# A change to a kernel

A Trainium2 kernel in Tile for eight cores. Each change is traced through the code before it is run; then its result is given, and at the end why.

## The inputs

From the reference program:

~~~python
kernel_name = 'mk_adj_resnorm_d2_adj_256_42c066'
~~~

The reference program's inputs, by name, type and shape, before any split over the cores:

~~~text
x: bfloat16 [16, 1024, 256]
adj: bfloat16 [16, 1024, 1024]
L0_gnn_W: bfloat16 [256, 256]
L0_gnn_a1: bfloat16 [256]
L0_gnn_a2: bfloat16 [256]
L0_gnn_g1: bfloat16 [1024]
L0_gnn_b1: bfloat16 [1024]
L0_gnn_g2: bfloat16 [1024]
L0_gnn_b2: bfloat16 [1024]
L0_gnn_g3: bfloat16 [256]
L0_gnn_b3: bfloat16 [256]
L1_gnn_W: bfloat16 [4, 256, 256]
L1_gnn_w1: bfloat16 [4, 256]
L1_gnn_b1: bfloat16 [4]
L1_gnn_w2: bfloat16 [4, 256]
L1_gnn_b2: bfloat16 [4]
L1_gnn_alpha: bfloat16 [4]
L1_gnn_bias: bfloat16 [4, 256]
~~~

## The kernel

This version passes the check below. Parts that the changes do not touch are left out, as marked.

~~~python
import concourse.bass as bass
import concourse.tile as tile
from concourse import mybir
from concourse.kernels.custom_comms.operand import get_peer_info
from concourse.libnrt import PhysicalAddress, logical_to_physical_core_id
from concourse.masks import make_identity
AF = mybir.ActivationFunctionType
OP = mybir.AluOpType
BF = mybir.dt.bfloat16
F32 = mybir.dt.float32
AX = mybir.AxisListType
N = 1024
NB = 2
NT = 8
F = 256
H = 4
EPS = 1e-5
BIG = 1e13
F1MAX = 36.0
def input_shard_spec():
    return {}
def exact_path(tc, ins, out, sv):
    nc = tc.nc
    V, G, S, T = nc.vector, nc.gpsimd, nc.scalar, nc.tensor
    MUL, ADD, SUB, MAX, MIN = OP.mult, OP.add, OP.subtract, OP.max, OP.min
    x, adj = ins["x"], ins["adj"]
    hd = nc.dram_tensor("hd", [16, N, F], F32)
    with tc.sbuf_pool(name="fc", bufs=1) as fc, tc.sbuf_pool(name="fw", bufs=2) as fw, tc.psum_pool(name="fp_", bufs=2) as fp:
        idb = fc.tile([128, 128], BF, name="idb")
        make_identity(nc, idb[:])
        idf = fc.tile([128, 128], F32, name="idf")
        V.tensor_copy(idf[:], idb[:])
        onf = fc.tile([128, 128], F32, name="onf")
        V.memset(onf[:], 1.0)
        mh = fc.tile([128, F], F32, name="mh")
        V.memset(mh[:], -0.5)
        def rowvec(nm, ap, n):
            t = fc.tile([128, n], BF, name=nm)
            nc.sync.dma_start(out=t[:], in_=ap.partition_broadcast(128))
            f = fc.tile([128, n], F32, name=nm + "f")
            V.tensor_copy(f[:], t[:])
            return f
# ... lines 43 to 52 left out
        om = fc.tile([128, H], F32, name="fom")
        V.tensor_scalar(om[:], al[:], -1.0, 1.0, MUL, ADD)
        W0 = fc.tile([128, 2, F], BF, name="fW0")
        nc.sync.dma_start(out=W0[:], in_=ins["L0_gnn_W"].rearrange("(ob p) f -> p ob f", p=128))
        W0T = fc.tile([128, 2, F], BF, name="fW0T")
        for kb in range(2):
            for ob in range(2):
                pt = fp.tile([128, 128], BF, name="ptb")
                T.transpose(pt[:], W0[:, ob, kb * 128 : (kb + 1) * 128], idb[:])
                V.tensor_copy(W0T[:, kb, ob * 128 : (ob + 1) * 128], pt[:])
        W1b = fc.tile([128, 2, H, F], BF, name="fW1b")
        W1 = fc.tile([128, 2, H, F], F32, name="fW1")
# ... lines 65 to 67 left out
        acc3 = fc.tile([128, 2, F], F32, name="acc3")
        V.memset(acc3[:], 0.0)
        def spread(dst, col):
            for q in range(2):
                pb = fp.tile([128, 512], F32, name="ps512")
                for k in range(4):
                    j = q * 4 + k
                    T.matmul(pb[:, k * 128 : (k + 1) * 128], col[:, j : j + 1].to_broadcast([128, 128]), idf[:], start=True, stop=True, skip_group_check=True)
                V.tensor_copy(dst[:, q * 512 : (q + 1) * 512], pb[:])
        sB = fc.tile([128, N], F32, name="sB")
        AB = fc.tile([128, N], F32, name="AB")
        DB = fc.tile([128, N], F32, name="DB")
# ... lines 80 to 82 left out
        def softmax_exp(dst, src):
            m = fw.tile([128, 2], F32, name="fm_")
            V.tensor_reduce(m[:, 0:1], src, AX.X, MAX)
            V.tensor_scalar(m[:, 0:1], m[:, 0:1], -1.0, None, MUL)
            S.activation(dst, src, AF.Exp, bias=m[:, 0:1])
            V.tensor_reduce(m[:, 1:2], dst, AX.X, ADD)
            V.reciprocal(m[:, 1:2], m[:, 1:2])
            return m[:, 1:2]
        def apply_rows(p, rhs):
            pT = fw.tile([128, NT, 128], F32, name="pT", bufs=1)
            for q in range(2):
                pb = fp.tile([128, 512], F32, name="ps512")
                for k in range(4):
                    j = q * 4 + k
                    T.transpose(pb[:, k * 128 : (k + 1) * 128], p[:, j * 128 : (j + 1) * 128], idf[:])
                V.tensor_copy(pT[:, q * 4 : q * 4 + 4, :].rearrange("p a b -> p (a b)"), pb[:])
            o = fp.tile([128, F], F32, name="po")
            for j in range(NT):
                T.matmul(o[:], pT[:, j, :], rhs[:, j, :], start=j == 0, stop=j == NT - 1)
            return o
        def elu(dst, u):
            e = fw.tile([128, F], F32, name="fe")
            V.tensor_scalar(e[:], u, 0.0, None, MIN)
            S.activation(e[:], e[:], AF.Exp)
            V.tensor_scalar(e[:], e[:], -1.0, None, ADD)
            V.tensor_tensor(dst, e[:], u, MAX)
        def layernorm(dst, v):
            st = fw.tile([128, 6], F32, name="fst")
            mv = fw.tile([128, 2], F32, name="fmv")
            V.bn_stats(st[:], v)
            V.bn_aggr(mv[:], st[:])
            V.tensor_scalar(mv[:, 1:2], mv[:, 1:2], EPS, None, ADD)
            G.tensor_tensor(mv[:, 1:2], mv[:, 1:2], mh[:, 0:1], OP.pow)
            V.tensor_scalar(dst, v, mv[:, 0:1], mv[:, 1:2], SUB, MUL)
        def rowdot(dst, a, w):
            t = fw.tile([128, F], F32, name="fdot")
            V.tensor_tensor(t[:], a, w, MUL)
            V.tensor_reduce(dst, t[:], AX.X, ADD)
        with tc.For_i(0, 16, 1) as b:
            xb = fw.tile([128, NT, F], BF, name="fxb", bufs=1)
            nc.sync.dma_start(out=xb[:], in_=x[bass.ds(b, 1)][0].rearrange("(t p) f -> p t f", p=128))
            ab = fw.tile([128, NT, N], BF, name="fab", bufs=1)
            nc.sync.dma_start(out=ab[:], in_=adj[bass.ds(b, 1)][0].rearrange("(t p) m -> p t m", p=128))
            xT = fw.tile([128, 2, N], BF, name="fxT", bufs=1)
            for t in range(NT):
                for kb in range(2):
                    pt = fp.tile([128, 128], BF, name="ptb")
                    T.transpose(pt[:], xb[:, t, kb * 128 : (kb + 1) * 128], idb[:])
                    V.tensor_copy(xT[:, kb, t * 128 : (t + 1) * 128], pt[:])
            Wh = fw.tile([128, NT, F], F32, name="fWh", bufs=1)
            ec = fw.tile([128, 2, NT], F32, name="fec")
            for t in range(NT):
                o = fp.tile([128, F], F32, name="po")
# ... lines 136 to 140 left out
            cc = fw.tile([128, NT], F32, name="fcc")
# ... lines 142 to 144 left out
            cB = fw.tile([128, N], F32, name="cB", bufs=1)
            spread(cB, cc)
            for t in range(NT):
                z = fw.tile([128, N], F32, name="fz")
                y = fw.tile([128, N], F32, name="fy")
# ... lines 150 to 156 left out
                hr = fw.tile([128, F], F32, name="fhr")
# ... lines 158 to 160 left out
                h2 = fw.tile([128, F], F32, name="fh2")
                V.tensor_tensor(h2[:], hr[:], hr[:], MUL)
                V.tensor_tensor(acc3[:, 1, :], acc3[:, 1, :], h2[:], ADD)
        tot = fp.tile([128, 512], F32, name="ps512")
        T.matmul(tot[:], onf[:], acc3[:].rearrange("p a b -> p (a b)"), start=True, stop=True)
        m3 = fc.tile([128, 2, F], F32, name="m3")
        s3 = fc.tile([128, 2, F], F32, name="s3_")
        V.tensor_scalar(m3[:].rearrange("p a b -> p (a b)"), tot[:], 1.0 / (16 * N), None, MUL)
        V.tensor_tensor(s3[:, 0, :], m3[:, 0, :], m3[:, 0, :], MUL)
        V.tensor_tensor(s3[:, 0, :], m3[:, 1, :], s3[:, 0, :], SUB)
        V.tensor_scalar(s3[:, 0, :], s3[:, 0, :], 0.0, EPS, MAX, ADD)
        G.tensor_tensor(s3[:, 0, :], s3[:, 0, :], mh[:], OP.pow)
        V.tensor_tensor(s3[:, 0, :], s3[:, 0, :], g3[:], MUL)
        V.tensor_tensor(s3[:, 1, :], s3[:, 0, :], m3[:, 0, :], MUL)
        V.tensor_tensor(s3[:, 1, :], b3[:], s3[:, 1, :], SUB)
        with tc.For_i(0, 16, 1) as b:
            xb = fw.tile([128, NT, F], BF, name="fxb", bufs=1)
            nc.sync.dma_start(out=xb[:], in_=x[bass.ds(b, 1)][0].rearrange("(t p) f -> p t f", p=128))
            ab = fw.tile([128, NT, N], BF, name="fab", bufs=1)
            nc.sync.dma_start(out=ab[:], in_=adj[bass.ds(b, 1)][0].rearrange("(t p) m -> p t m", p=128))
            hh = fc.tile([128, NT, F], F32, name="fhh")
            nc.sync.dma_start(out=hh[:], in_=hd[bass.ds(b, 1)][0].rearrange("(t p) f -> p t f", p=128))
            x1 = fc.tile([128, NT, F], F32, name="fx1")
            x1T = fc.tile([128, 2, N], F32, name="fx1T")
            acc = fc.tile([128, NT, F], F32, name="facc")
            V.memset(acc[:], 0.0)
            for t in range(NT):
                u = fw.tile([128, F], F32, name="fu")
                V.tensor_tensor(u[:], hh[:, t, :], s3[:, 0, :], MUL)
                V.tensor_tensor(u[:], u[:], s3[:, 1, :], ADD)
                v = fw.tile([128, F], F32, name="fv_")
# ... lines 192 to 194 left out
                pb = fp.tile([128, 512], F32, name="ps512")
# ... lines 196 to 198 left out
            for h in range(H):
                hs = slice(h * F, (h + 1) * F)
                ft = fc.tile([128, NT, F], F32, name="fft")
                fcx = fw.tile([128, 2, NT], F32, name="fcx")
                for t in range(NT):
                    o = fp.tile([128, F], F32, name="po")
# ... lines 205 to 211 left out
                f2B = fw.tile([128, N], F32, name="cB", bufs=1)
                spread(f2B, fcx[:, 1, :])
                for t in range(NT):
                    z = fw.tile([128, N], F32, name="fz")
                    y = fw.tile([128, N], F32, name="fy")
                    c = fw.tile([128, 1], F32, name="fcs")
# ... lines 218 to 224 left out
                    c2 = fw.tile([128, 1], F32, name="fcs2")
# ... lines 226 to 229 left out
                    u = fw.tile([128, F], F32, name="fu")
                    V.tensor_tensor(u[:], o[:], bi[:, hs], ADD)
                    V.tensor_tensor(u[:], u[:], x1[:, t, :], ADD)
                    v = fw.tile([128, F], F32, name="fv_")
                    elu(v[:], u[:])
                    V.tensor_tensor(acc[:, t, :], acc[:, t, :], v[:], ADD)
            ob = fw.tile([128, NT, F], BF, name="fob", bufs=1)
            for t in range(NT):
                v = fw.tile([128, F], F32, name="fv_")
# ... lines 239 to 241 left out
def kernel(tc, ins, outs):
    nc = tc.nc
    GRP = [list(range(8))]
    x, adj, out = ins["x"], ins["adj"], outs[0]
    import contextlib
    with contextlib.ExitStack() as outer, contextlib.ExitStack() as ctx:
# ... lines 248 to 252 left out
        l0p = l0.enter_context(tc.sbuf_pool(name="l0p", bufs=1, side="left"))
# ... lines 254 to 256 left out
        ET = mybir.EngineType
        V, G, S, T = nc.vector, nc.gpsimd, nc.scalar, nc.tensor
        MUL, ADD, SUB, MAX, MIN = OP.mult, OP.add, OP.subtract, OP.max, OP.min
        pid = nc.sync.partition_id()
        first = [pid == 0, nc.scalar.partition_id() == 0]
        def mine(ap, b):
            return ap[bass.ds(pid * 2 + b, 1)]
        xT = l0p.tile([128, 2, NB, N], BF, name="xT", tag="xT")
        aT = l0p.tile([128, 4], BF, name="aT")
        W0 = l0p.tile([128, 2, F], BF, name="W0")
# ... lines 267 to 273 left out
        prm = l0p.tile([128, 128], BF, name="prm")
        V.memset(prm[:], 0.0)
        r0 = 0
        for nm in ("L0_gnn_g1", "L0_gnn_b1", "L0_gnn_g2", "L0_gnn_b2", "L0_gnn_g3", "L0_gnn_b3"):
            n = 8 if nm[-1] in "12" else 2
            G.dma_start(out=prm[r0 : r0 + n, :], in_=ins[nm].rearrange("(r c) -> r c", c=128))
            r0 += n
        adjT = big.tile([128, NB, NT, N], BF, name="adjT")
        xn = l0b.tile([128, NB * NT, F], BF, name="xn")
        W1 = cst.tile([128, 2, H, F], BF, name="W1")
        w12 = l0p.tile([128, 2, H, F], BF, name="w12")
        hb = l0p.tile([128, 3, H], BF, name="hb")
        bias = cst.tile([128, H, F], BF, name="bias")
        def late_loads():
            q = nc.sync
            for h in range(H):
                q.dma_start(out=W1[:, :, h, :], in_=ins["L1_gnn_W"][h].rearrange("(kb p) o -> p kb o", p=128))
            for k, nm in enumerate(("L1_gnn_w1", "L1_gnn_w2")):
                q.dma_start(out=w12[:, k], in_=ins[nm].rearrange("h o -> (h o)").partition_broadcast(128).rearrange("p (h o) -> p h o", h=H))
            for k, nm in enumerate(("L1_gnn_alpha", "L1_gnn_b1", "L1_gnn_b2")):
                q.dma_start(out=hb[:, k], in_=ins[nm][:].partition_broadcast(128))
            q.dma_start(out=bias[:], in_=ins["L1_gnn_bias"].rearrange("h o -> (h o)").partition_broadcast(128).rearrange("p (h o) -> p h o", h=H))
            for b in range(NB):
                q.dma_start(out=xn[:, b * NT : (b + 1) * NT, :], in_=mine(x, b)[0].rearrange("(t p) f -> p t f", p=128))
        def load_adj(b):
            for jb in range(NT):
                nc.sync.dma_start_transpose(out=adjT[:, b, jb, :], in_=mine(adj, b)[0, :, jb * 128 : (jb + 1) * 128])
        ident = cst.tile([128, 128], BF, name="ident")
        make_identity(nc, ident[:])
        ones = cst.tile([128, 128], BF, name="ones")
        V.memset(ones[:], 1.0)
        mhalf = cst.tile([128, 16], F32, name="mhalf")
        V.memset(mhalf[:], -0.5)
        neg1 = cst.tile([128, 1], F32, name="neg1")
        V.memset(neg1[:], -1.0)
        identf = cst.tile([128, 128], F32, name="identf")
        V.tensor_copy(identf[:], ident[:])
        onesf = cst.tile([128, 128], F32, name="onesf")
        V.memset(onesf[:], 1.0)
        E3 = l0p.tile([128, NB * NT, 3], BF, name="E3")
        V.memset(E3[:, :, 0:1], 1.0)
        T3 = l0p.tile([128, NT, NB, 3], F32, name="T3")
        V.memset(T3[:, :, :, 0:1], float(N))
        def rsqrt(out_ap, in_ap, tmp):
            V.tensor_scalar(tmp, in_ap, EPS, None, ADD)
            G.tensor_tensor(out_ap, tmp, mhalf[:, 0 : in_ap.shape[-1]], OP.pow)
        def last(ap, n):
            if len(ap.shape) == 2:
                return ap.rearrange("p (t o) -> p t o", o=1).to_broadcast([ap.shape[0], ap.shape[1], n])
            return ap.rearrange("p t (b o) -> p t b o", o=1).to_broadcast([ap.shape[0], ap.shape[1], ap.shape[2], n])
        rc1 = l0p.tile([128, 8, 17], F32, name="rc1")
        rc2 = l0p.tile([128, 8, 16], F32, name="rc2")
        rc3 = l0p.tile([128, 8, 4], F32, name="rc3")
# ... lines 327 to 329 left out
        def ready(rc):
            cm = tc.collective(replica_groups=GRP, shared_outs=[rc], sems=1)
            cur.append((cm, cm.__enter__()))
        def exchange(rc, pay):
            cm, cc = cur.pop()
            cc.remote_dma_broadcast_einops(rc, pay, remote_sem=cc.sems[0], repeat="R p f -> S p R f")
            cc.wait_inc(cc.sems[0], 16, acquire=[rc])
            cm.__exit__(None, None, None)
        prmT = keep.tile([128, 36], F32, name="prmT")
        g1c, b1c, g2c, b2c = (prmT[:, 8 * k : 8 * k + 8] for k in range(4))
        g3c, b3c = prmT[:, 32:34], prmT[:, 34:36]
        v = l0p.tile([128, 2, 2], F32, name="v")
        vb = l0p.tile([128, 2, 128], BF, name="vb")
        v12 = l0p.tile([128, 2, 2], BF, name="v12")
        W0T = l0p.tile([128, 2, F], BF, name="W0T")
        Wh = l0p.tile([128, NB * NT, F], BF, name="Wh")
        eij = l0p.tile([128, NB * NT, 2], F32, name="eij")
# ... lines 347 to 349 left out
        ebc = pe.tile([128, NB, N], F32, name="ebc")
        ejp = pe.tile([128, NB * NT, 2], F32, name="ejp")
        vp = pe.tile([128, 2, 2], F32, name="vp", tag="m")
# ... lines 353 to 359 left out
        st = l0p.tile([128, NB, 2, 6], F32, name="st")
        mv = l0p.tile([128, NB, 2], F32, name="mv")
        esb = l0p.tile([128, NB, N], BF, name="esb")
        g = l0p.tile([128, NB, NT], F32, name="g")
        wtp = pe.tile([128, 2, F], BF, name="wtp", tag="tb0")
        for kb in range(2):
            for ob in range(2):
                T.transpose(wtp[:, kb, ob * 128 : (ob + 1) * 128], W0[:, ob, kb * 128 : (kb + 1) * 128], ident[:])
        S.copy(W0T[:], wtp[:])
        for b in range(NB):
# ... lines 370 to 373 left out
            for jb in range(NT):
                for kb in range(2):
                    T.matmul(ejp[:, b * NT + jb, :], xT[:, kb, b, jb * 128 : (jb + 1) * 128], v12[:, kb, :], start=b == 0 and jb == 0 and kb == 0, stop=kb == 1, skip_group_check=True)
            V.bn_aggr(mv[:, b, :], st[:, b])
            V.tensor_scalar(g[:, b, :], ejp[:, b * NT : (b + 1) * NT, 1], mv[:, b, 0:1], None, ADD)
        ready(rc1[:])
        pay1 = l0p.tile([128, 17], F32, name="pay1")
        g2s = l0p.tile([128, NB, NT], F32, name="g2s")
# ... lines 382 to 388 left out
        pt = pe.tile([128, 128], BF, name="pt", tag="m")
        T.transpose(pt[:], prm[:], ident[:])
        V.tensor_copy(prmT[:], pt[:, 0:36])
        V.tensor_copy(eij[:], ejp[:])
# ... lines 393 to 396 left out
        T2 = l0p.tile([128, NB, 2], F32, name="T2")
# ... lines 398 to 400 left out
        V.tensor_scalar(T2[:, :, 1:2], T2[:, :, 1:2], float(N), None, MUL)
        V.tensor_copy(T3[:, :, :, 1:3], T2[:].rearrange("p (o b) c -> p o b c", o=1).to_broadcast([128, NT, NB, 2]))
        S.copy(esb[:, 1, :], ebc[:, 1, :])
        for t2 in range(NT):
            wp = pe.tile([128, 2, F], F32, name="wp", tag=f"tb{t2 % 2}")
            for k in range(2):
                t = t2 * 2 + k
                b, jb = divmod(t, NT)
                for kb in range(2):
                    T.matmul(wp[:, k, :], xT[:, kb, b, jb * 128 : (jb + 1) * 128], W0T[:, kb, :], start=k == 0 and kb == 0, stop=kb == 1, skip_group_check=True)
            S.copy(Wh[:, t2 * 2 : t2 * 2 + 2, :], wp[:])
        s1 = keep.tile([128, 17], F32, name="s1")
        V.tensor_reduce(s1[:], rc1[:].rearrange("p r f -> p f r"), AX.X, ADD)
        V.tensor_scalar(s1[:], s1[:], 1.0 / 16, None, MUL)
        var1 = l0p.tile([128, 8], F32, name="var1")
        tmp8 = l0p.tile([128, 8], F32, name="tmp8")
        sj = keep.tile([128, 8], F32, name="sj")
        cj = l0p.tile([128, NT, NB], F32, name="cj")
        V.tensor_tensor(tmp8[:], s1[:, 0:8], s1[:, 0:8], MUL)
        V.tensor_tensor(var1[:], s1[:, 8:16], tmp8[:], SUB)
        V.tensor_scalar(var1[:], var1[:], s1[:, 16:17], 0.0, ADD, MAX)
        rsqrt(sj[:], var1[:], tmp8[:])
        V.tensor_tensor(cj[:], ej, last(s1[:, 0:8], NB), SUB)
        V.tensor_tensor(sj[:], sj[:], g1c, MUL)
        V.tensor_tensor(cj[:], cj[:], last(sj[:], NB), MUL)
        ss = l0p.tile([128, 8], F32, name="ss")
# ... lines 427 to 429 left out
        rs = l0p.tile([128, 8], F32, name="rs")
        th = l0p.tile([128, NT, NB], F32, name="th")
        thb = l0p.tile([128, NT, NB], BF, name="thb")
# ... lines 433 to 436 left out
        for b in range(NB):
            tbs.append(wk.tile([128, N], BF, name="tbs", tag="tbs"))
            for q in range(2):
                tb = pe.tile([128, 512], F32, name="tb", tag=f"tb{q}")
                for k in range(4):
                    jb = q * 4 + k
                    T.matmul(tb[:, k * 128 : (k + 1) * 128], thb[:, jb, b : b + 1].to_broadcast([128, 128]), ident[:], start=True, stop=True, skip_group_check=True)
                S.copy(tbs[b][:, q * 512 : (q + 1) * 512], tb[:])
        s2j = l0p.tile([128, 8], F32, name="s2j")
        c2 = l0p.tile([128, NT, NB], F32, name="c2")
        V.tensor_scalar(s2j[:], sj[:], 0.2, None, MUL)
        V.tensor_scalar(c2[:], cj[:], 0.2, None, MUL)
        L = big.tile([128, NB, NT, N], BF, name="L")
        zts = {}
        zz = Pp.tile([128, NT, N], BF, name="P")
        def lz(k):
            b, jb = divmod(k, NT)
            zts[k] = zz[:, k, :] if k < 8 else wk.tile([128, N], BF, name="zt", tag="zt", bufs=3)
            S.activation(zts[k][:], esb[:, b, :], AF.Identity, bias=c2[:, jb, b : b + 1], scale=s2j[:, jb : jb + 1])
        def lzp(k):
            b, jb = divmod(k, NT)
            zts[k] = wk.tile([128, N], BF, name="zt", tag="zt", bufs=3)
            G.tensor_scalar(zts[k][:], L[:, b, jb, :], 0.2, 0.0, MUL, ADD)
        def lz1(k, eng):
            b, jb = divmod(k, NT)
            eng.tensor_scalar(L[:, b, jb, :], esb[:, b, :], sj[:, jb : jb + 1], cj[:, jb, b : b + 1], MUL, ADD)
        def lmax(k):
            b, jb = divmod(k, NT)
            V.tensor_tensor(L[:, b, jb, :], L[:, b, jb, :], zts[k][:], MAX)
        pos = l0p.tile([128, 3, 8], F32, name="pos")
        CL = l0p.tile([128, NT, NB, 2], F32, name="CL")
        CQ = l0p.tile([128, NT, NB, 3], F32, name="CQ")
        KT = l0p.tile([128, NT, NB, 3], F32, name="KT")
        K2 = l0p.tile([128, 2, NT], F32, name="K2")
        scj = l0p.tile([128, NT, NB], F32, name="scj")
# ... lines 472 to 481 left out
        Sp = pe.tile([128, NT, NB, 3], F32, name="Sp", tag="m")
        npool = 0
        for b in range(NB):
            for ib in range(NT):
                t = b * NT + ib
                M = wk.tile([128, N], BF, name="M", tag="M", bufs=3)
                V.tensor_scalar(M[:], tbs[b][:], eij[:, t, 0:1], None, OP.is_lt)
                for jb in range(NT):
                    T.matmul(Sp[:, jb, b, :], M[:, jb * 128 : (jb + 1) * 128], E3[:, t, :], start=ib == 0 and jb == 0 and b == 0, stop=ib == NT - 1, skip_group_check=True)
                if b == 0 and ib == 0:
                    V.tensor_tensor(KT[:, :, :, 0:2], CL[:], T3[:, :, :, 0:2], MUL)
# ... lines 493 to 505 left out
        pay2 = l0p.tile([128, 2, NT], F32, name="pay2")
# ... lines 507 to 519 left out
        s2 = l0p.tile([128, 2, NT], F32, name="s2")
        V.tensor_reduce(s2[:].rearrange("p s t -> p (s t)"), rc2[:].rearrange("p r f -> p f r"), AX.X, ADD)
        Aj = keep.tile([128, NT], F32, name="Aj")
        Dj = keep.tile([128, NT], F32, name="Dj")
        t8b = l0p.tile([128, NT], F32, name="t8b")
        t8c = l0p.tile([128, NT], F32, name="t8c")
        V.tensor_scalar(s2[:, 0, :], s2[:, 0, :], 1.0 / (5 * 16 * N), None, MUL)
        V.tensor_tensor(t8b[:], s2[:, 0, :], s2[:, 0, :], MUL)
        V.scalar_tensor_tensor(t8b[:], s2[:, 1, :], 1.0 / (25 * 16 * N), t8b[:], MUL, SUB)
        V.tensor_scalar(t8b[:], t8b[:], 0.0, None, MAX)
        rsqrt(Aj[:], t8b[:], t8c[:])
# ... lines 531 to 536 left out
        V.tensor_tensor(Dj[:], Aj[:], s2[:, 0, :], MUL)
        V.tensor_tensor(Dj[:], b2c, Dj[:], SUB)
        pe_ctx.__exit__(None, None, None)
        h0 = l0b.tile([128, NB * NT, F], BF, name="h0")
        h0s = l0p.tile([128, NB * NT, F], BF, name="h0s", tag="xT")
        rden0 = l0p.tile([128, NB * NT], F32, name="rden0")
        emp = cst.tile([128, NB * NT], F32, name="emp")
        fm = cst.tile([128, 35], F32, name="fm")
        pay3 = l0p.tile([128, 4], F32, name="pay3")
        hbf = cst.tile([128, 3, H], F32, name="hbf")
        oma = cst.tile([128, H], F32, name="oma")
        b12 = cst.tile([128, 1, H], F32, name="b12")
        wf = l0p.tile([128, 2, 2, H], F32, name="wf")
        wf12 = cst.tile([128, 2, 2, H], BF, name="wf12")
        W1a = cst.tile([128, 2, H, F], BF, name="W1a")
        pa_ctx = tc.psum_pool(name="pa", bufs=1)
        pa = pa_ctx.__enter__()
        dps = pa.tile([128, NB * NT], F32, name="dps")
        nps = [pa.tile([128, 2, F], F32, name=f"n{k}") for k in range(7)]
        def evac(b, k, bank):
            sl = slice(b * NT + 2 * k, b * NT + 2 * k + 2)
            if b == 0 or k % 2 == 0:
                V.tensor_tensor(h0[:, sl, :], bank[:], last(rden0[:, sl], F), MUL)
            else:
                for q in range(2):
                    S.activation(h0[:, b * NT + 2 * k + q, :], bank[:, q, :], AF.Copy, scale=rden0[:, b * NT + 2 * k + q : b * NT + 2 * k + q + 1])
        def sq(b, k):
            sl = slice(b * NT + 2 * k, b * NT + 2 * k + 2)
            (V if b else G).tensor_tensor(h0s[:, sl, :], h0[:, sl, :], h0[:, sl, :], MUL)
        extra = []
        for kb in range(2):
# ... lines 568 to 570 left out
        scr = l0p.tile([128, F], BF, name="scr")
        def do_E(b):
            for jb in range(NT):
                S.activation(L[:, b, jb, :], adjT[:, b, jb, :], AF.Exp)
        def do_extra(n):
            for _ in range(n):
                if extra:
                    kb, q, h = extra.pop(0)
                    V.scalar_tensor_tensor(scr[:], W1[:, kb, h, :], 1.0, w12[:, q, h, :], MUL, MUL, accum_out=wf[:, kb, q, h : h + 1])
        V.tensor_copy(hbf[:], hb[:])
        V.tensor_scalar(oma[:], hbf[:, 0], -1.0, 1.0, MUL, ADD)
        V.tensor_tensor(b12[:, 0], hbf[:, 1], hbf[:, 2], ADD)
        for kb in range(2):
            for h in range(H):
                G.tensor_scalar(W1a[:, kb, h, :], W1[:, kb, h, :], hbf[:, 0, h : h + 1], 0.0, MUL, ADD)
        bankmap = ([0, 1, 2, 3], [4, 5, 6, 0])
        rest = list(range(3, 16))
        for b in range(NB):
            U = Pp.tile([128, NT, N], BF, name="P")
            if b == 1:
                banks = nps[4:7] + [pa.tile([128, 2, F], F32, name="n0")]
            else:
                banks = nps[0:4]
            for jb in range(NT):
                Y = L[:, b, jb, :]
# ... lines 596 to 600 left out
                if b == 1:
                    do_extra(2 if jb >= 4 else 1)
                for ib in range(NT):
                    T.matmul(dps[:, b * NT + ib : b * NT + ib + 1], Y[:, ib * 128 : (ib + 1) * 128], ones[:, 0:1], start=jb == 0 and ib == 0 and b == 0, stop=jb == NT - 1, skip_group_check=True)
                for ib in range(NT):
                    T.matmul(banks[ib // 2][:, ib % 2, :], U[:, jb, ib * 128 : (ib + 1) * 128], Wh[:, b * NT + jb, :], start=jb == 0 and ib % 2 == 0, stop=jb == NT - 1, skip_group_check=True)
            if b == 1:
                ready(rc3[:])
            bsl = slice(b * NT, (b + 1) * NT)
            V.reciprocal(rden0[:, bsl], dps[:, bsl])
            if b == 0:
                for k in range(4):
                    evac(b, k, banks[k])
                    sq(b, k)
            else:
                do_E(0)
                for k in (0, 2, 1, 3):
# ... lines 618 to 620 left out
        sps = pa.tile([128, 4], F32, name="sps", tag="n1")
        for t in range(NB * NT):
            for q in range(4):
                src = (h0, h0s)[q // 2]
                T.matmul(sps[:, q : q + 1], src[:, t, (q % 2) * 128 : (q % 2 + 1) * 128], ones[:, 0:1], start=t == 0 and q == 0, stop=t == NB * NT - 1, skip_group_check=True)
        V.tensor_copy(pay3[:], sps[:])
        exchange(rc3[:], pay3[:])
        do_E(1)
        do_extra(4)
        dgp = pa.tile([128, NB * NT], F32, name="dgp", tag="n2")
        for t in range(NB * NT):
            b, ib = divmod(t, NT)
            for jb in range(NT):
                T.matmul(dgp[:, t : t + 1], adjT[:, b, jb, ib * 128 : (ib + 1) * 128], ones[:, 0:1], start=t == 0 and jb == 0, stop=jb == NT - 1, skip_group_check=True)
        V.tensor_copy(wf12[:], wf[:])
        s3 = l0p.tile([128, 4], F32, name="s3")
        V.tensor_reduce(s3[:], rc3[:].rearrange("p r f -> p f r"), AX.X, ADD)
        V.tensor_scalar(s3[:], s3[:], 1.0 / (16 * N), None, MUL)
        t4 = l0p.tile([128, 2], F32, name="t4")
        t4b = l0p.tile([128, 2], F32, name="t4b")
        scsh = l0p.tile([128, 4], F32, name="scsh")
        V.tensor_tensor(t4[:], s3[:, 0:2], s3[:, 0:2], MUL)
        V.tensor_tensor(t4[:], s3[:, 2:4], t4[:], SUB)
        V.tensor_scalar(t4[:], t4[:], 0.0, None, MAX)
        rsqrt(scsh[:, 0:2], t4[:], t4b[:])
        V.tensor_tensor(scsh[:, 0:2], scsh[:, 0:2], g3c, MUL)
        V.tensor_tensor(t4[:], scsh[:, 0:2], s3[:, 0:2], MUL)
        V.scalar_tensor_tensor(scsh[:, 2:4], b3c, 1.0, t4[:], ADD, SUB)
        bc3 = l0b.tile([128, 2, F], BF, name="bc3")
        bp = pa.tile([128, 512], F32, name="bp", tag="n5")
        for q in range(4):
            T.matmul(bp[:, q * 128 : (q + 1) * 128], scsh[:, q : q + 1].to_broadcast([128, 128]), identf[:], start=True, stop=True, skip_group_check=True)
        S.copy(bc3[:].rearrange("p s f -> p (s f)"), bp[:])
        V.tensor_scalar(emp[:], dgp[:], 0.0, None, OP.is_equal)
        V.tensor_tensor(fm[:, 0:16], rden0[:], dps[:], MAX)
        pa_ctx.__exit__(None, None, None)
        man.close()
        l0.close()
# ... lines 659 to 661 left out
        x1f = big.tile([128, F + NB * NT * F], BF, name="x1")
        x1 = x1f[:, F:].rearrange("p (t f) -> p t f", f=F)
        G.memset(x1f[:, 0:F], 0.0)
        x1T = big.tile([128, 2, NB, N], BF, name="x1T")
        lnst = cst.tile([128, NB * NT, 6], F32, name="lnst")
        lnmv = cst.tile([128, NB * NT, 2], F32, name="lnmv")
        rstd = cst.tile([128, NB * NT], F32, name="rstd")
        rtmp = cst.tile([128, NB * NT], F32, name="rtmp")
        nmr = cst.tile([128, NB * NT], F32, name="nmr")
        us, as_, vs = {}, {}, {}
        def ln_a(grp):
            ts_ = slice(grp * 4, grp * 4 + 4)
            us[grp] = u = wk.tile([128, 4, F], BF, name="u0", tag="tbs")
            V.tensor_tensor(u[:], h0[:, ts_, :], bc3[:, 0:1, :].to_broadcast([128, 4, F]), MUL)
            V.tensor_tensor(u[:], u[:], bc3[:, 1:2, :].to_broadcast([128, 4, F]), ADD)
            as_[grp] = a = wk.tile([128, 4, F], BF, name="a0", tag="M", bufs=3)
            S.activation(a[:], u[:], AF.Exp, bias=neg1[:])
        def ln_b(grp):
            ts_ = slice(grp * 4, grp * 4 + 4)
            u, a = us[grp], as_[grp]
            V.tensor_scalar(a[:], a[:], 1.0, None, MIN)
            V.tensor_tensor(u[:], u[:], a[:], MAX)
            vs[grp] = vv = wk.tile([128, 4, F], BF, name="vv", tag="zt", bufs=3)
            V.tensor_tensor(vv[:], u[:], xn[:, ts_, :], ADD)
            for k in range(4):
                t = grp * 4 + k
                V.bn_stats(lnst[:, t, :], vv[:, k, :])
            for k in range(4):
                t = grp * 4 + k
                V.bn_aggr(lnmv[:, t, :], lnst[:, t, :])
            V.tensor_scalar(rtmp[:, ts_], lnmv[:, ts_, 1], EPS, None, ADD)
            G.tensor_tensor(rstd[:, ts_], rtmp[:, ts_], mhalf[:, 0:4], OP.pow)
        def ln_c(grp):
            vv = vs[grp]
            ts_ = slice(grp * 4, grp * 4 + 4)
            if grp >= 2:
                V.scalar_tensor_tensor(nmr[:, ts_], lnmv[:, ts_, 0], -1.0, rstd[:, ts_], MUL, MUL)
            for k in range(4):
                t = grp * 4 + k
                if grp < 2 and k % 2:
                    V.tensor_scalar(x1[:, t, :], vv[:, k, :], lnmv[:, t, 0:1], rstd[:, t : t + 1], SUB, MUL)
                    continue
                if grp < 2:
                    V.scalar_tensor_tensor(nmr[:, t : t + 1], lnmv[:, t, 0:1], -1.0, rstd[:, t : t + 1], MUL, MUL)
                S.activation(x1[:, t, :], vv[:, k, :], AF.Identity, bias=nmr[:, t : t + 1], scale=rstd[:, t : t + 1])
            tp = lp.tile([128, 2, 512], BF, name="tp", tag="g")
            for k in range(4):
                t = grp * 4 + k
                for kb in range(2):
                    T.transpose(tp[:, kb, k * 128 : (k + 1) * 128], x1[:, t, kb * 128 : (kb + 1) * 128], ident[:])
            b, ih = divmod(grp, 2)
            S.copy(x1T[:, :, b, ih * 512 : (ih + 1) * 512], tp[:])
        r12 = cst.tile([128, NB * NT, 2, H], F32, name="r12")
        rdE = cst.tile([128, NB * NT], F32, name="rdE")
        cE = cst.tile([128, H, NB * NT], F32, name="cE")
        outt = x1
        PIECES = [(0, 0, 8), (1, 0, 2), (1, 2, 2), (1, 4, 2), (1, 6, 2)]
        rec = [nc.dram_tensor(f"rec{k}", [8, 128, n * F + (F if k == 0 else 0)], BF) for k, (_, _, n) in enumerate(PIECES)]
        ald = nc.dram_tensor("ald", [NB, H, N], BF)
        fx, al, VW, VT, vwd, ev = {}, {}, {}, {}, {}, {}
        def do_f2(b):
            f2p = lp.tile([128, NT, 2, H], F32, name="f2p", tag="g")
            for jb in range(NT):
                for kb in range(2):
                    T.matmul(f2p[:, jb].rearrange("p q h -> p (q h)"), x1T[:, kb, b, jb * 128 : (jb + 1) * 128], wf12[:, kb].rearrange("p q h -> p (q h)"), start=kb == 0 and jb == 0, stop=kb == 1, skip_group_check=True)
            f2b = l1a.tile([128, NT, H], F32, name="f2b")
            V.tensor_tensor(f2b[:], f2p[:, :, 1, :], b12[:].to_broadcast([128, NT, H]), ADD)
            for q, sc in ((0, 1.0), (1, -0.8)):
                S.activation(r12[:, b * NT : (b + 1) * NT, q, :], f2b[:], AF.Exp, scale=sc)
            V.tensor_reduce(fm[:, 32 + b : 33 + b], f2p[:, :, 0, :], AX.XY, MAX)
            a4 = l1a.tile([H, N], BF, name="a4")
            for ih in range(2):
                fa = lp.tile([H, 512], F32, name="fa", tag="g")
                for kb in range(2):
                    T.matmul(fa[:], wf12[:, kb, 0, :], x1T[:, kb, b, ih * 512 : (ih + 1) * 512], start=kb == 0, stop=kb == 1)
                S.activation(a4[:, ih * 512 : (ih + 1) * 512], fa[:], AF.Exp, scale=0.8)
            nc.sync.dma_start(out=ald[b], in_=a4[:])
        def do_alpha(b, h):
            al[b, h] = l1a.tile([128, N], BF, name="al", bufs=3)
            nc.sync.dma_start(out=al[b, h][:], in_=ald[b, h].partition_broadcast(128))
        def do_fts(b, hf):
            hs = (hf * 2, hf * 2 + 1)
            for h in hs:
                fx[b, h] = l1a.tile([128, NT, 257], BF, name="fx", bufs=4)
                G.tensor_copy(fx[b, h][:, :, 256], r12[:, b * NT : (b + 1) * NT, 0, h])
            for jb in range(NT):
                t = b * NT + jb
                fp = lp.tile([128, 2, F], F32, name="fp", tag="g")
                for kb in range(2):
                    T.matmul(fp[:].rearrange("p a b -> p (a b)"), x1T[:, kb, b, jb * 128 : (jb + 1) * 128], W1a[:, kb, hf * 2 : hf * 2 + 2, :].rearrange("p a b -> p (a b)"), start=kb == 0, stop=kb == 1)
                for k, h in enumerate(hs):
                    S.activation(fx[b, h][:, jb, 0:256], fp[:, k, :], AF.Copy, scale=r12[:, t, 0, h : h + 1])
        def do_VT(b):
            dE = lp.tile([128, NT], F32, name="dE", tag="g")
            for jb in range(NT):
                for ib in range(NT):
                    T.matmul(dE[:, ib : ib + 1], L[:, b, jb, ib * 128 : (ib + 1) * 128], ones[:, 0:1], start=jb == 0 and ib == 0, stop=jb == NT - 1, skip_group_check=True)
            bsl = slice(b * NT, (b + 1) * NT)
            V.reciprocal(rdE[:, bsl], dE[:])
            V.tensor_tensor(fm[:, 16 + b * NT : 16 + (b + 1) * NT], rdE[:, bsl], dE[:], MAX)
            if b == 1:
                V.tensor_scalar(fm[:, 32:34], fm[:, 32:34], F1MAX, 1e30, OP.is_gt, MUL)
                V.tensor_reduce(fm[:, 34:35], r12[:].rearrange("p t q h -> p (t q h)"), AX.X, MAX)
                bad = cst.tile([128, 2], F32, name="bad")
                badb = cst.tile([128, 1], BF, name="badb")
                V.tensor_reduce(bad[:, 0:1], fm[:], AX.X, MAX)
                V.tensor_scalar(bad[:, 1:2], bad[:, 0:1], BIG, -1.0, OP.is_le, MUL)
                V.tensor_scalar(badb[:], bad[:, 1:2], 1.0, None, ADD)
                fx["bad"] = badb
            for h in range(H):
                V.tensor_scalar(cE[:, h, bsl], emp[:, bsl], hbf[:, 0, h : h + 1], oma[:, h : h + 1], MUL, ADD)
                V.tensor_tensor(cE[:, h, bsl], cE[:, h, bsl], rdE[:, bsl], MUL)
            VT[b] = l1a.tile([128, 2, N], BF, name="VT", bufs=2)
            for ih in range(2):
                for fb in range(2):
                    vp_ = lp.tile([128, 512], F32, name="vp_", tag="g")
                    for jb in range(NT):
                        T.matmul(vp_[:], x1[:, b * NT + jb, fb * 128 : (fb + 1) * 128], L[:, b, jb, ih * 512 : (ih + 1) * 512], start=jb == 0, stop=jb == NT - 1)
                    if fb and b:
                        V.tensor_copy(VT[b][:, fb, ih * 512 : (ih + 1) * 512], vp_[:])
                    else:
                        S.copy(VT[b][:, fb, ih * 512 : (ih + 1) * 512], vp_[:])
        def do_VW(b, h):
            VW[b, h] = l1b.tile([128, NT, F], BF, name="VW", bufs=3)
            for i2 in range(NT // 2):
                fp = lp.tile([128, 2, F], F32, name="fp", tag="g")
                for k in range(2):
                    ib = i2 * 2 + k
                    for kb in range(2):
                        T.matmul(fp[:, k, :], VT[b][:, kb, ib * 128 : (ib + 1) * 128], W1[:, kb, h, :], start=k == 0 and kb == 0, stop=kb == 1, skip_group_check=True)
                    t = b * NT + ib
                    if b and h >= 2:
                        V.scalar_tensor_tensor(VW[b, h][:, ib, :], fp[:, k, :], cE[:, h, t : t + 1], x1[:, t, :], MUL, ADD)
                    else:
                        ev[b, h] = S.activation(VW[b, h][:, ib, :], fp[:, k, :], AF.Copy, scale=cE[:, h, t : t + 1])
            if not (b and h >= 2):
                G.dma_start(out=VW[b, h][:], in_=x1[:, b * NT : (b + 1) * NT, :], accum_op=ADD)
            vwd[b, h] = G.dma_start(out=VW[b, h][:], in_=bias[:, h : h + 1, :].to_broadcast([128, NT, F]), accum_op=ADD)
        Pt = {}
        def do_P(b, h):
            if (b, h) in ((0, 2), (1, 1)):
                P = L[:, 0]
            elif (b, h) == (1, 2):
                P = L[:, 1]
            else:
                P = Pp.tile([128, NT, N], BF, name="P")
            Pt[b, h] = P
            for jb in (7, 0, 6, 1, 5, 2, 3, 4):
                t = b * NT + jb
                V.tensor_scalar(P[:, jb, :], al[b, h][:], r12[:, t, 1, h : h + 1], None, MAX)
                eng = G if jb >= 5 else V
                eng.tensor_tensor(P[:, jb, :], P[:, jb, :], adjT[:, b, jb, :], MUL)
        accs, fr = {}, {}
        def do_B(b, h, t0=0, nt=NT):
            P = Pt[b, h]
            if h == 0 and t0 == 0:
                accs[b] = l1b.tile([128, NT, F], BF, name="acc", bufs=1)
            acc = accs[b]
            gs = min(nt, 4)
            for g0 in range(t0, t0 + nt, gs):
                u1f = l1b.tile([128, 4, F], BF, name="u1", bufs=3)
                u1 = u1f[:, 0:gs, :]
                for ib0 in range(g0, g0 + gs, 2):
                    np_ = lpn.tile([128, 2, 512], F32, name="np_")
                    rdn = cst.tile([128, 2], F32, name="rdn", bufs=4)
# ... lines 827 to 836 left out
                eef = l1b.tile([128, 4, F], BF, name="ee", bufs=3)
# ... lines 838 to 840 left out
                if h == 0:
                    V.tensor_tensor(acc[:, isl, :], ee, u1, MAX)
                else:
                    V.tensor_tensor(ee, ee, u1, MAX)
                    if h == H - 1 or b == 1:
                        V.tensor_tensor(acc[:, isl, :], acc[:, isl, :], ee, ADD)
                    else:
                        G.dma_start(out=acc[:, isl, :], in_=ee, accum_op=ADD)
                if h == H - 1:
                    ts_ = slice(b * NT + g0, b * NT + g0 + gs)
                    fvf = l1b.tile([128, 4, F], F32, name="fv", bufs=2)
                    fv = fvf[:, 0:gs, :]
                    V.scalar_tensor_tensor(fv, acc[:, isl, :], 1.0 / H, x1[:, ts_, :], MUL, ADD)
                    fr["fv0", g0] = fvf
        def ln0(g0, behind):
            fv = fr["fv0", g0]
            ts_ = slice(g0, g0 + 4)
            for k in range(4):
                V.bn_stats(lnst[:, g0 + k, :], fv[:, k, :])
            for k in range(4):
                V.bn_aggr(lnmv[:, g0 + k, :], lnst[:, g0 + k, :])
            V.tensor_scalar(rtmp[:, ts_], lnmv[:, ts_, 1], EPS, None, ADD)
            G.tensor_tensor(rstd[:, ts_], rtmp[:, ts_], mhalf[:, 0:4], OP.pow)
            V.scalar_tensor_tensor(nmr[:, ts_], lnmv[:, ts_, 0], -1.0, rstd[:, ts_], MUL, MUL)
            for k in range(4):
                t = g0 + k
                a = S.activation(outt[:, t, :], fv[:, k, :], AF.Identity, bias=nmr[:, t : t + 1], scale=rstd[:, t : t + 1])
                tc.add_manual_dep(a.ins, behind.ins.name, mybir.DependencyInfo(mybir.DependencyClass.NoSync, mybir.DependencyReason.DATA), reason="evacuations first")
        SEQ = [(h, p) for p in range(4) for h in (1, 2, 3)]
        LAST = len(SEQ) - 1
        def s_pe(s):
            h, p = SEQ[s]
            np_ = lpn.tile([128, 2, 512], F32, name="np_")
            fr["np", s] = np_
            for k in range(2):
                ib = 2 * p + k
                for jb in range(NT):
                    T.matmul(np_[:, k, 0:257], Pt[1, h][:, jb, ib * 128 : (ib + 1) * 128], fx[1, h][:, jb, :], start=jb == 0, stop=jb == NT - 1)
        def s_r(s):
            np_ = fr["np", s]
            rdn = cst.tile([128, 2], F32, name="rdn", bufs=4)
            fr["rdn", s] = rdn
            V.tensor_scalar(rdn[:], np_[:, :, 256], 1e-30, None, MAX)
            V.reciprocal(rdn[:], rdn[:])
        def s_a(s):
            h, p = SEQ[s]
            u1 = l1b.tile([128, 4, F], BF, name="u1", bufs=3)[:, 0:2, :]
            fr["u", s] = u1
            np_, rdn = fr["np", s], fr["rdn", s]
            for k in range(2):
                if s == LAST:
                    V.scalar_tensor_tensor(u1[:, k, :], np_[:, k, 0:256], rdn[:, k : k + 1], VW[1, h][:, 2 * p + k, :], MUL, ADD)
                else:
                    S.activation(u1[:, k, :], np_[:, k, 0:256], AF.Copy, scale=rdn[:, k : k + 1])
        def s_d(s):
            h, p = SEQ[s]
            u1 = fr["u", s]
            V.tensor_tensor(u1[:], u1[:], VW[1, h][:, 2 * p : 2 * p + 2, :], ADD)
        def s_x(s):
            ee = l1b.tile([128, 4, F], BF, name="ee", bufs=3)[:, 0:2, :]
            fr["e", s] = ee
            if s == LAST:
                for k in range(2):
                    S.activation(ee[:, k, :], fr["u", s][:, k, :], AF.Exp)
            else:
                S.activation(ee[:], fr["u", s][:], AF.Exp)
        def s_e(s):
            h, p = SEQ[s]
            ee, u1, acc = fr["e", s], fr["u", s], accs[1][:, 2 * p : 2 * p + 2, :]
            V.tensor_scalar(ee[:], ee[:], 1.0, -1.0, MIN, ADD)
            V.tensor_tensor(ee[:], ee[:], u1[:], MAX)
            if h == 1 or h == 2 and p < 3:
                G.tensor_scalar(ee[:], ee[:], 1.0 / H, 0.0, MUL, ADD)
                G.tensor_tensor(fr["fv", p][:], fr["fv", p][:], ee[:], ADD)
        def s_v0():
            for p in range(4):
                if p % 2 == 0:
                    fr["fvf", p // 2] = l1b.tile([128, 4, F], F32, name="fv", bufs=2)
                fv = fr["fvf", p // 2][:, (p % 2) * 2 : (p % 2) * 2 + 2, :]
                fr["fv", p] = fv
                G.tensor_scalar(fv[:], accs[1][:, 2 * p : 2 * p + 2, :], 1.0 / H, 0.0, MUL, ADD)
                G.tensor_tensor(fv[:], fv[:], x1[:, NT + 2 * p : NT + 2 * p + 2, :], ADD)
        def s_v(s):
            h, p = SEQ[s]
            fv, ee = fr["fv", p], fr["e", s]
            for k in range(2) if s == LAST else (slice(0, 2),):
                V.scalar_tensor_tensor(fv[:, k, :], ee[:, k, :], 1.0 / H, fv[:, k, :], MUL, ADD)
        def s_f(s):
            h, p = SEQ[s]
            fv = fr["fv", p]
            t = NT + 2 * p
            for k in range(2):
                V.bn_stats(lnst[:, t + k, :], fv[:, k, :])
            for k in range(2):
                V.bn_aggr(lnmv[:, t + k, :], lnst[:, t + k, :])
            ts_ = slice(t, t + 2)
            V.tensor_scalar(rtmp[:, ts_], lnmv[:, ts_, 1], EPS, None, ADD)
            G.tensor_tensor(rstd[:, ts_], rtmp[:, ts_], mhalf[:, 0:2], OP.pow)
        def s_n(p, split, eng=S):
            t = NT + 2 * p
            ts_ = slice(t, t + 2)
            fv = fr["fv", p]
            if eng is S:
                V.scalar_tensor_tensor(nmr[:, ts_], lnmv[:, ts_, 0], -1.0, rstd[:, ts_], MUL, MUL)
            for k in range(2):
                if k == 0 and split or eng is V:
                    fr["last"] = V.tensor_scalar(outt[:, t + k, :], fv[:, k, :], lnmv[:, t + k, 0:1], rstd[:, t + k : t + k + 1], SUB, MUL)
                else:
                    S.activation(outt[:, t + k, :], fv[:, k, :], AF.Identity, bias=nmr[:, t + k : t + k + 1], scale=rstd[:, t + k : t + k + 1])
        def tail():
# ... lines 951 to 978 left out
            s_f(LAST)
            s_n(3, True)
            send(4)
        gat = []
        def send(p):
# ... lines 984 to 987 left out
            for arm in tc.SwitchCoreId([ET.Pool], n=128):
# ... lines 989 to 991 left out
                if r or p == 0:
                    cc.remote_dma(
                        rec[p][r],
                        x1f[:, 0 if p == 0 else F + (b * NT + t0) * F : F + (b * NT + t0 + nt) * F],
                        remote_sem=cc.sems[p],
                        pid=info.peer_pid,
# ... lines 998 to 1000 left out
                if r == 0:
                    n = sum(get_peer_info(q, arm.pa).peer_dma_mask.bit_count() for q in peers[(1 if p else 0) :])
                    cc.wait_inc(cc.sems[p], n, acquire=[rec[p][(1 if p else 0) :]])
            if p == 0:
                with nc.allow_non_contiguous_dma(reason="one flag a core"):
# ... lines 1006 to 1013 left out
            if nt > 2:
                for r in range(1, 8):
                    dmas.append(
                        nc.sync.dma_start(
                            out=out[r * 2 + b, rows].rearrange("(t p) f -> p t f", p=128),
                            in_=rec[p][r][:, (F if p == 0 else 0) :].rearrange("p (t f) -> p t f", f=F),
                            cond=first[0],
                        )
                    )
            else:
                for t in range(nt):
                    dmas.append(
# ... lines 1026 to 1031 left out
            if b == 0:
                for r, dma in enumerate(dmas):
                    tc.add_manual_dep(dma.ins, vwd[1, 1 if r < 1 else 3].ins.name, mybir.DependencyInfo(mybir.DependencyClass.Sync, mybir.DependencyReason.DATA), reason="stores behind loads")
        flb = cst.tile([1, 8], BF, name="flb")
        flf = cst.tile([1, 1], F32, name="flf")
        fli = cst.tile([1, 1], mybir.dt.int32, name="fli")
        V.memset(flb[:], 0.0)
        ln_a(0)
        ln_a(1)
        ln_b(0)
        ln_b(1)
        ln_c(0)
        ln_c(1)
        do_f2(0)
        do_alpha(0, 0)
        do_alpha(0, 1)
        ln_a(2)
        ln_a(3)
        do_VT(0)
        ln_b(2)
        do_P(0, 0)
        ln_b(3)
        do_fts(0, 0)
        ln_c(2)
        ln_c(3)
        l0r.close()
        l1b = ctx.enter_context(tc.sbuf_pool(name="l1b", bufs=1, side="right"))
# ... lines 1059 to 1073 left out
        do_fts(1, 0)
        do_VT(1)
        do_P(1, 0)
        do_B(0, 3)
# ... lines 1078 to 1086 left out
        bps = lp.tile([128, 1], F32, name="bps", tag="g")
        T.matmul(bps[:], ones[:], fx["bad"][:], start=True, stop=True)
        V.tensor_copy(x1f[:, 0:1], bps[:])
        V.tensor_copy(flb[:, 0:1], bps[0:1, :])
# ... lines 1091 to 1100 left out
        tc.add_manual_dep(i1.ins, fr["last"].ins.name, mybir.DependencyInfo(mybir.DependencyClass.NoSync, mybir.DependencyReason.DATA), reason="after the last piece")
# ... lines 1102 to 1107 left out
~~~

## The check

Each version is built for the chip and then run in the instruction-level simulator with its race detector on. The run must end, and the outputs must be finite and agree with the reference within bounds. A version can fail by a data race, a semaphore race, a deadlock, NaN or inf, wrong values, a read of memory that it has not written, or a refusal by the build. The simulator fills memory that was never written with NaN and refuses most reads of bytes that still belong to an earlier tile. Tile gives a tile its slot at its first write; tiles of one tag take their slots in the order in which the code first writes them, while other ready work may be reordered; a deadlock over slots is found when the kernel is built.

## Change 1, to the kernel above

~~~diff
--- before.py
+++ after.py
@@ -638,18 +638,20 @@
         V.tensor_scalar(s3[:], s3[:], 1.0 / (16 * N), None, MUL)
         t4 = l0p.tile([128, 2], F32, name="t4")
         t4b = l0p.tile([128, 2], F32, name="t4b")
-        scsh = l0p.tile([128, 4], F32, name="scsh")
+        scsh = l0p.tile([128, 2], F32, name="scsh")
+        scb = l0p.tile([128, 4], BF, name="scb")
         V.tensor_tensor(t4[:], s3[:, 0:2], s3[:, 0:2], MUL)
         V.tensor_tensor(t4[:], s3[:, 2:4], t4[:], SUB)
         V.tensor_scalar(t4[:], t4[:], 0.0, None, MAX)
         rsqrt(scsh[:, 0:2], t4[:], t4b[:])
         V.tensor_tensor(scsh[:, 0:2], scsh[:, 0:2], g3c, MUL)
         V.tensor_tensor(t4[:], scsh[:, 0:2], s3[:, 0:2], MUL)
-        V.scalar_tensor_tensor(scsh[:, 2:4], b3c, 1.0, t4[:], ADD, SUB)
+        V.tensor_copy(scb[:, 0:2], scsh[:, 0:2])
+        V.scalar_tensor_tensor(scb[:, 2:4], b3c, 1.0, t4[:], ADD, SUB)
         bc3 = l0b.tile([128, 2, F], BF, name="bc3")
         bp = pa.tile([128, 512], F32, name="bp", tag="n5")
         for q in range(4):
-            T.matmul(bp[:, q * 128 : (q + 1) * 128], scsh[:, q : q + 1].to_broadcast([128, 128]), identf[:], start=True, stop=True, skip_group_check=True)
+            T.matmul(bp[:, q * 128 : (q + 1) * 128], scb[:, q : q + 1].to_broadcast([128, 128]), ident[:], start=True, stop=True, skip_group_check=True)
         S.copy(bc3[:].rearrange("p s f -> p (s f)"), bp[:])
         V.tensor_scalar(emp[:], dgp[:], 0.0, None, OP.is_equal)
         V.tensor_tensor(fm[:, 0:16], rden0[:], dps[:], MAX)
@@ -672,8 +674,9 @@
         def ln_a(grp):
             ts_ = slice(grp * 4, grp * 4 + 4)
             us[grp] = u = wk.tile([128, 4, F], BF, name="u0", tag="tbs")
-            V.tensor_tensor(u[:], h0[:, ts_, :], bc3[:, 0:1, :].to_broadcast([128, 4, F]), MUL)
-            V.tensor_tensor(u[:], u[:], bc3[:, 1:2, :].to_broadcast([128, 4, F]), ADD)
+            eng = G if grp == 1 else V
+            eng.tensor_tensor(u[:], h0[:, ts_, :], bc3[:, 0:1, :].to_broadcast([128, 4, F]), MUL)
+            eng.tensor_tensor(u[:], u[:], bc3[:, 1:2, :].to_broadcast([128, 4, F]), ADD)
             as_[grp] = a = wk.tile([128, 4, F], BF, name="a0", tag="M", bufs=3)
             S.activation(a[:], u[:], AF.Exp, bias=neg1[:])
         def ln_b(grp):
@@ -751,7 +754,7 @@
                     T.matmul(fp[:].rearrange("p a b -> p (a b)"), x1T[:, kb, b, jb * 128 : (jb + 1) * 128], W1a[:, kb, hf * 2 : hf * 2 + 2, :].rearrange("p a b -> p (a b)"), start=kb == 0, stop=kb == 1)
                 for k, h in enumerate(hs):
                     S.activation(fx[b, h][:, jb, 0:256], fp[:, k, :], AF.Copy, scale=r12[:, t, 0, h : h + 1])
-        def do_VT(b):
+        def do_dE(b):
             dE = lp.tile([128, NT], F32, name="dE", tag="g")
             for jb in range(NT):
                 for ib in range(NT):
@@ -759,6 +762,10 @@
             bsl = slice(b * NT, (b + 1) * NT)
             V.reciprocal(rdE[:, bsl], dE[:])
             V.tensor_tensor(fm[:, 16 + b * NT : 16 + (b + 1) * NT], rdE[:, bsl], dE[:], MAX)
+            for h in range(H):
+                V.tensor_scalar(cE[:, h, bsl], emp[:, bsl], hbf[:, 0, h : h + 1], oma[:, h : h + 1], MUL, ADD)
+                V.tensor_tensor(cE[:, h, bsl], cE[:, h, bsl], rdE[:, bsl], MUL)
+        def do_VT(b):
             if b == 1:
                 V.tensor_scalar(fm[:, 32:34], fm[:, 32:34], F1MAX, 1e30, OP.is_gt, MUL)
                 V.tensor_reduce(fm[:, 34:35], r12[:].rearrange("p t q h -> p (t q h)"), AX.X, MAX)
@@ -768,9 +775,6 @@
                 V.tensor_scalar(bad[:, 1:2], bad[:, 0:1], BIG, -1.0, OP.is_le, MUL)
                 V.tensor_scalar(badb[:], bad[:, 1:2], 1.0, None, ADD)
                 fx["bad"] = badb
-            for h in range(H):
-                V.tensor_scalar(cE[:, h, bsl], emp[:, bsl], hbf[:, 0, h : h + 1], oma[:, h : h + 1], MUL, ADD)
-                V.tensor_tensor(cE[:, h, bsl], cE[:, h, bsl], rdE[:, bsl], MUL)
             VT[b] = l1a.tile([128, 2, N], BF, name="VT", bufs=2)
             for ih in range(2):
                 for fb in range(2):
@@ -1039,8 +1043,10 @@
         ln_a(0)
         ln_a(1)
         ln_b(0)
+        do_dE(0)
+        do_dE(1)
+        ln_c(0)
         ln_b(1)
-        ln_c(0)
         ln_c(1)
         do_f2(0)
         do_alpha(0, 0)
~~~

### Trace

1. The hunks, in the diff's order.
 - Hunk 1: `scsh` shrinks to `[128, 2]` F32. A new `scb` `[128, 4]` BF in `l0p` takes the scale (by `V.tensor_copy`) and the shift. The four matmuls into `bp` (tag `n5`) read `scb` and `ident` in place of `scsh` and `identf`.
 - Hunk 2: in `ln_a`, both tensor_tensors for `grp == 1` go to `nc.gpsimd`. Tile `u0`, tag `tbs`.
 - Hunks 3 to 5: `do_VT` is split. `do_dE(b)` takes the `dE` matmuls (pool `lp`, tag `g`), `rdE`, the `fm[:, 16:32]` writes and the `cE` loop. `do_VT` keeps the `badb` block and the `VT` matmuls.
 - Hunk 6: the order becomes `ln_b(0)`, `do_dE(0)`, `do_dE(1)`, `ln_c(0)`, `ln_b(1)`, `ln_c(1)`.

2. Is every byte of `scb` written before the matmuls read it? `V.tensor_copy(scb[:, 0:2], scsh[:, 0:2])` writes columns 0 and 1. `V.scalar_tensor_tensor(scb[:, 2:4], b3c, 1.0, t4[:], ADD, SUB)` writes columns 2 and 3. The loop reads q = 0, 1, 2, 3, one column each, so all four are covered. `scsh[:, 0:2]` is final before the copy, since the multiply by `g3c` precedes it in the code, and `t4` still reads the unrounded F32 scale. No printed line reads `scsh[:, 2:4]` any longer. Tile orders the VectorE-to-VectorE and VectorE-to-TensorE reads through tile access history.

3. Does the BF rounding move values? Previously the F32 column was spread through `identf` into `bp`, and `S.copy(bc3..., bp[:])` rounded to BF because `bc3` is BF. Now the rounding comes first. A product with an identity holds one nonzero term, bf16 times 1.0, accumulated in FP32, so `bp` holds the bf16 number exactly and the final copy to BF changes nothing. For q = 0 the columns 0 to 127 get scale for features 0 to 127; q = 1 gets features 128 to 255; q = 2 and 3 the shift. The layout `p s f` is kept. The difference is at most that of the FP32 matmul path against the bf16 path, a last-bit matter.

4. Are the operands legal? Both matmul operands are now BF, output F32 in PSUM. `thb[:, jb, b : b + 1].to_broadcast([128, 128])` with `ident` is the same form with the same dtypes. Each matmul has `start=True` and writes 128 disjoint columns of one 2 KiB bank; the PSUM page says such a start clears bits over the bank but not data, and nothing accumulates here, so the earlier slices survive. The scalar_tensor_tensor writes BF to SBUF, which raises no PSUM dtype rule. `ident` lives in `cst` and was filled by `make_identity` long before. Space: `scsh` and `scb` differ from before by one tiny tile; negligible.

5. Can GpSimd run `ln_a(1)`? `u` is in `wk`, `h0` and `bc3` in `l0b`; all are SBUF. `bc3` is no PSUM tile, the PSUM one being `bp`, already copied out. Trip grp = 1: `ts_` = 4 to 8, `h0[:, 4:8, :]`, shape [128, 4, 256], with `bc3[:, 0:1, :]` broadcast to match. The second op reads `u` in place. The GPSIMD page warns that consecutive Pool instructions do not order different cores; here each partition is read by the core that wrote it, and Tile adds the waits anyway. The result then goes to `S.activation(a[:], u[:], AF.Exp, ...)`, a tracked read. BF rounding between the two ops is as on VectorE, so the values agree.

6. Could the shift to GpSimd form a slot cycle? Tag `tbs` is first written by grp 0 on VectorE, then grp 1 on GpSimd, in code order. `tbs` held two live tiles earlier (`tbs[0]` and `tbs[1]`), so grp 0 and 1 need only their release, by the `M` compares and whatever else read them, all earlier. GpSimd next carries the `pow` of `ln_b(0)`, which stands behind `ln_a(1)`; that one needs only `h0`, `bc3` and the slot, none of which depends on `ln_b(0)`. The queue drains.

7. Does `do_dE` read anything not yet made? `L[:, 0]` was rewritten by `do_E(0)` and `L[:, 1]` by `do_E(1)`, both before `pa_ctx` closed. `emp` was written by the `is_equal` line, `hbf` and `oma` in the attention phase. `rdE`, `cE`, `fm` are `cst` tiles; their names are bound before the calls. `emp[:, bsl]` uses the local `bsl` of `do_dE`, 0 to 8 and 8 to 16. Calling `do_dE(1)` before `x1` of batch 1 exists is harmless, as no line of it touches `x1`. `lp` is opened in left-out lines, at or before the point where `ln_c` used it; whether it is open at `do_dE` follows from the fact that both calls stand in the same straight run after the definitions.

8. Does the body left in `do_VT` still bind its names? It uses `b`, `ih`, `fb`, `jb`, `NT`, `L`, `x1`, `VT`; `bsl` occurs in no remaining line. For b == 1, `V.tensor_reduce(bad[:, 0:1], fm[:], AX.X, MAX)` reads all 35 columns: 0 to 15 from `rden0`/`dps`, 16 to 31 from the two `do_dE` calls, 32 and 33 from `do_f2`, 34 from the line above. The call to `do_f2(1)` falls in left-out lines, which this diff leaves alone. Complete.

9. PSUM accumulation in `dE`: jb = 0, ib = 0 has start and clears the bank; ib = 1 to 7 at jb = 0 find clear bits and overwrite; jb = 1 to 7 add; jb = 7 stops. Eight columns of one bank, one tile each for b = 0 and 1. `V.reciprocal(rdE[:, bsl], dE[:])` and the `fm` line are the only readers, so the slot in tag `g` is freed early. Two more `g` tiles precede `tp`, and their release needs VectorE work whose inputs are the TensorE matmuls and nothing of `ln_c`. A cycle would need `dE` to wait for `tp`; the code order puts it the other way.

10. Later overwriting of `L`: `P = L[:, 0]` for (0, 2) and (1, 1), `L[:, 1]` for (1, 2). The `dE` reads now come sooner, while `do_VT` still reads `L` for `vp_` at its old place. Tile's write-after-read tracking covers both. `cE` is consumed in `do_VW`, which comes after `VT[b]`, so it is ready.

11. Swapping `ln_c(0)` ahead of `ln_b(1)`: `ln_c(0)` reads `vs[0]`, `lnmv[:, 0:4]`, `rstd[:, 0:4]`, all from `ln_b(0)`. `ln_b(1)` writes columns 4 to 8 and a second `zt` tile out of three. Tag `M` holds `a0` for groups 0 and 1, two of three. No key is looked up before it is set.

12. Weighing: no fault was found. The riskiest new access is `scb` in the matmul, closed by the two writes of columns 0:2 and 2:4 and by `bc3` having been BF already. Next is the early `do_dE(1)`, closed by `do_E(1)` standing before `pa_ctx.__exit__`. The residue is the unseen `lp` buffering and the left-out calls. The forecast is that the version passes.

Verdict before the run: it passes the check (chance of passing: 92 in 100).

### Result

The version passed the check.

## Why change 1 passed

A near version read memory that it had not written, or went out of bounds:

~~~text
concourse.bass_interp.WorkerFailure: Worker process crashed during simulation: 1 (exit code 1), 2 (exit code 1), 3 (exit code 1), 4 (exit code 1), 5 (exit code 1), 6 (exit code 1), 7 (exit code 1), 8 (exit code 1)
Worker 1 raised RuntimeError: Attempt to read data for sbuf tensor cE_1296 (id: 122) accessed memory that's uninitialized
(The other workers' errors are in this exception's `raised`, and on stderr.)
~~~

From that version to this one:

~~~diff
--- before.py
+++ after.py
@@ -763,4 +763,7 @@
             V.reciprocal(rdE[:, bsl], dE[:])
             V.tensor_tensor(fm[:, 16 + b * NT : 16 + (b + 1) * NT], rdE[:, bsl], dE[:], MAX)
+            for h in range(H):
+                V.tensor_scalar(cE[:, h, bsl], emp[:, bsl], hbf[:, 0, h : h + 1], oma[:, h : h + 1], MUL, ADD)
+                V.tensor_tensor(cE[:, h, bsl], cE[:, h, bsl], rdE[:, bsl], MUL)
         def do_VT(b):
             if b == 1:
@@ -773,7 +776,4 @@
                 V.tensor_scalar(badb[:], bad[:, 1:2], 1.0, None, ADD)
                 fx["bad"] = badb
-            for h in range(H):
-                V.tensor_scalar(cE[:, h, bsl], emp[:, bsl], hbf[:, 0, h : h + 1], oma[:, h : h + 1], MUL, ADD)
-                V.tensor_tensor(cE[:, h, bsl], cE[:, h, bsl], rdE[:, bsl], MUL)
             VT[b] = l1a.tile([128, 2, N], BF, name="VT", bufs=2)
             for ih in range(2):
~~~

The change could most easily have broken at `cE`. `cE` is `[128, H, NB * NT]`, 16 columns per head, and `bsl` chooses which 8 are written. `do_dE` sets its own `bsl = slice(b * NT, (b + 1) * NT)`, so `do_dE(0)` fills 0 to 7 and `do_dE(1)` fills 8 to 15, both ahead of `ln_c(0)` and so of any `do_VW`.

In the near version the `cE` loop stayed in `do_VT`, while the assignment of `bsl` had gone to `do_dE`. The name is still bound. `kernel` itself assigns `bsl` in its earlier `for b in range(NB)` loop, whose last trip has b = 1, so the closure gives `slice(8, 16)`. By Python's scoping `do_VT(0)` then computes columns 8 to 15, and `do_VT(1)` the same ones again. Columns 0 to 7 are never written.

`do_VW(0, h)` reads `cE[:, h, t : t + 1]` with `t = b * NT + ib`, that is 0 to 7. The message names exactly this tensor: "sbuf tensor cE_1296 ... uninitialized". It does not name the reading instruction; `do_VW(0, ...)` is the likely one.

The rule comes from the code (which `bsl` a function sees) and from the check's stated refusal of unwritten reads. Before the change, `do_VT` bound `bsl` itself, which protected the loop there.

On a chip. No chip run of this version is shown, and a pass in the simulator leaves that open.

The trace in hindsight. Steps 7 and 8 decided it: "uses the local `bsl` of `do_dE`, 0 to 8 and 8 to 16", and `bsl` "occurs in no remaining line" of `do_VT`. Together they cover all 16 columns of `cE`. Neither mentions the `bsl` that `kernel` binds, through which a line left behind would have built and failed only when run, and step 12 ranked `scb` as riskiest instead. 

Step 6 rests on the slot count of tag `tbs`, and steps 7 and 9 on pool `lp`, both set in left-out lines; step 8 rests on a left-out call of `do_f2(1)`. The pass settles these doubts for the build and the simulator: no slot deadlock when the kernel is built, no unwritten column of `fm`, and the rounding through `scb` within bounds.

To carry over. When a function is split, look up every local name the moved and remaining lines use: a name that lost its local assignment may still resolve to an enclosing function's variable left at its last loop value, so check which columns each call then writes against those read.
